# A change to a kernel

A Trainium2 kernel in raw Bass. Each change is traced through the code before it is run; then its result is given, and at the end why.

## The inputs

From the reference program:

~~~python
kernel_name = 'mk_sandwich_d1_jaxref_r4_19d24e'
~~~

The reference program's inputs, by name, type and shape:

~~~text
L0_attn_u: float32 [8, 512, 256]
L0_attn_in_proj_w: float32 [1024, 256]
L0_attn_out_proj_w: float32 [256, 512]
L0_attn_fwd_conv_w: float32 [512, 1, 4]
L0_attn_fwd_conv_b: float32 [512]
L0_attn_fwd_x_proj_w: float32 [96, 512]
L0_attn_fwd_dt_w: float32 [512, 64]
L0_attn_fwd_dt_b: float32 [512]
L0_attn_fwd_A_log: float32 [512, 16]
L0_attn_fwd_D: float32 [512]
L0_attn_bwd_conv_w: float32 [512, 1, 4]
L0_attn_bwd_conv_b: float32 [512]
L0_attn_bwd_x_proj_w: float32 [96, 512]
L0_attn_bwd_dt_w: float32 [512, 64]
L0_attn_bwd_dt_b: float32 [512]
L0_attn_bwd_A_log: float32 [512, 16]
L0_attn_bwd_D: float32 [512]
L0_ffn_w_gate: int32 [768, 256]
L0_ffn_w_up: int32 [768, 256]
L0_ffn_w_down: int32 [256, 768]
~~~

## The kernel

This version passes the check below. Parts that the changes do not touch are left out, as marked.

~~~python
from contextlib import ExitStack
import concourse.bass as bass
from concourse import mybir
F32 = mybir.dt.float32
I32 = mybir.dt.int32
ALU = mybir.AluOpType
ACT = mybir.ActivationFunctionType
P = 128
BATCH, L, D_MODEL = 8, 512, 256
D_INNER, N_STATE, DT_RANK, D_CONV = 512, 16, 64, 4
HIDDEN = 768
J = D_INNER // P
K_MODEL = D_MODEL // P
T = L // P
H = HIDDEN // P
PROJ = DT_RANK + 2 * N_STATE
BIAS_ROW = PROJ
PAD = D_CONV - 1
STEPS = 2 * N_STATE
SLOTS = STEPS * J
RING = 4
LN_EPS = 1e-5
SCALE = 1.0 / 127.0
A_LOG_MAX = 84.0
TAIL, HERE, NEXT = -1, 0, 1
def pieces():
    out = [(0, "gate", 0, TAIL, 0)]
    out += [(1 + 1 * t, "z", t, HERE, 1) for t in range(T)]
    out += [(6 + 2 * k, "gated_t", k, TAIL, 1) for k in range(J)]
    out += [(14 + 3 * h, "out_proj", h, TAIL, 1) for h in range(2)]
    out += [(21, "norm_x1", 0, TAIL, 0)]
    out += [(24 + 1 * k, "x1_t", k, TAIL, 1) for k in range(K_MODEL)]
    for i in range(H):
        out += [(27 + 3 * i, "gate_proj", i, TAIL, 1), (28 + 3 * i, "up_proj", i, TAIL, 1)]
    out += [(46 + 3 * h, "down_proj", h, TAIL, 1) for h in range(2)]
    out += [(36 + 7 * j, "dt_bwd", j, HERE, 1) for j in range(J)]
    out += [(61, "norm_in", 0, NEXT, 0)]
    out += [(64 + k, "x_t", k, NEXT, 1) for k in range(K_MODEL)]
    for j in range(J):
        out += [(67 + 8 * j, "in_proj", j, NEXT, 1), (70 + 8 * j, "conv_fwd", j, NEXT, 1),
                (71 + 8 * j, "conv_bwd", j, NEXT, 1)]
    out += [(98 + 2 * r, "x_proj", r, NEXT, 1) for r in range(2)]
    out += [(102 + r, "c_t", r, NEXT, 1) for r in range(2)]
    out += [(105 + 6 * j, "dt_fwd", j, NEXT, 1) for j in range(J)]
    out += [(107 + 6 * t, "d_term", t, NEXT, 1) for t in range(T)]
    return sorted(out, key=lambda x: x[0])
PIECES = pieces()
BY_SLOT = {s: [x[1:] for x in PIECES if x[0] == s] for s in range(SLOTS)}
PER_ITERATION = sum(x[4] for x in PIECES)
FILLS = {row: [x for x in PIECES if x[3] == row] for row in (TAIL, HERE, NEXT)}
N_TAIL = sum(x[4] for x in FILLS[TAIL])
N_NEXT = sum(x[4] for x in FILLS[NEXT])
assert PER_ITERATION % 2 == 0
class Row:
    def __init__(self, number, i=None, step=0):
        self.number, self.i, self.step = number, i, step
        self.parity = number % 2
    def __add__(self, n):
        return Row(self.number + n, self.i, self.step)
    def count(self, per, more):
        fixed = per * self.number + more
        if self.i is None:
            return fixed if fixed > 0 else None
        return self.i * (per * self.step) + fixed
    def last(self):
        return self.i is None and self.number == BATCH - 1
    def index(self):
        return self.number if self.i is None else self.i * self.step + self.number
def fill_number(row, name, arg):
    for at, x in enumerate(PIECES):
        if x[1:3] == (name, arg):
            break
    whose = x[3]
    before = sum(y[4] for y in PIECES[:at])
    it = row + (-whose)
    if it.i is None and it.number == -1:
        before = sum(y[4] for y in PIECES[:at] if y[3] == NEXT)
# ... lines 78 to 81 left out
        before = sum(y[4] for y in PIECES[:at] if y[3] == TAIL)
        return 0, N_NEXT + PER_ITERATION * BATCH - N_TAIL - N_NEXT + before
    if it.i is None and it.number == BATCH - 1:
        before = sum(y[4] for y in PIECES[:at] if y[3] != NEXT)
        return 0, N_NEXT + PER_ITERATION * it.number - N_TAIL + before
    return PER_ITERATION, N_NEXT - N_TAIL + before, it
class Fill:
    def __init__(self, row, name, arg):
        got = fill_number(row, name, arg)
        self.it = got[2] if len(got) == 3 else Row(0)
        self.per, self.more = got[0], got[1]
        number = self.more + self.per * self.it.number
        self.bank = number % 2
    def order(self):
        return self.per * self.it.number + self.more
    def filled(self):
        return self.it.count(self.per, self.more + 1)
    def emptied(self, after=1):
        fixed = self.more + self.per * self.it.number
        half = (fixed - self.bank) // 2 + after
        if self.it.i is None or self.per == 0:
            return half if half > 0 else None
        return self.it.i * (self.per * self.it.step // 2) + half
def wait(eng, semaphore, value):
    if value is not None:
        eng.wait_ge(semaphore, value)
def walk(eng, unit, piece, drain):
    def iteration(row, tail, following):
        for slot in range(SLOTS):
            unit(row, slot)
            for name, arg, whose, _ in BY_SLOT[slot]:
                if (whose != TAIL or tail) and (whose != NEXT or following):
                    piece(row + whose, name, arg)
        drain(row)
    for _, name, arg, whose, _ in PIECES:
        if whose == NEXT:
            piece(Row(0), name, arg)
    iteration(Row(0), False, True)
    with eng.Fori(0, (BATCH - 2) // 2) as i:
        iteration(Row(1, i, 2), True, True)
        iteration(Row(2, i, 2), True, True)
    iteration(Row(BATCH - 1), True, False)
    for _, name, arg, whose, _ in PIECES:
        if whose == TAIL:
            piece(Row(BATCH - 1), name, arg)
def build(nc, a, out):
    ctx = ExitStack()
    with ctx:
        def sb(name, shape, dt=F32):
            return ctx.enter_context(nc.sbuf_tensor(name, shape, dt))
        def sem(name):
            return ctx.enter_context(nc.semaphore(name))
        decay = ctx.enter_context(nc.psum_tensor("decay", [P, RING, L], F32))
        h_t = ctx.enter_context(nc.psum_tensor("h_t", [P, 2, D_INNER], F32))
        banks = ctx.enter_context(nc.psum_tensor("banks", [P, 2, 512], F32))
# ... lines 137 to 150 left out
        eps = sb("eps", [P, 1])
        marker = sb("marker", [P, 1])
        x = sb("x", [P, T, D_MODEL])
        x1 = sb("x1", [P, T, D_MODEL])
        normed = sb("normed", [P, T, D_MODEL])
        normed_t = sb("normed_t", [P, K_MODEL, L])
        stats = sb("stats", [P, T, 6])
        mean_var = sb("mean_var", [P, T, 2])
        log_var = sb("log_var", [P, T])
        rstd = sb("rstd", [P, T])
        x_in = sb("x_in", [P, 2, L + 2 * PAD])
        xc = sb("xc", [P, 2, J, L])
        proj = sb("proj", [PROJ + 1, 2, L])
        c_nat = sb("c_nat", [P, 2, 2, T, N_STATE])
        sp_e = sb("sp_e", [P, L])
        sp_log = sb("sp_log", [P, L])
        sp_w = sb("sp_w", [P, L])
        dt = sb("dt", [P, 2, J, L])
        dtx = sb("dtx", [P, 2, J, L])
        b_wide = sb("b_wide", [P, RING, L])
        drive = sb("drive", [P, RING, L])
# ... lines 172 to 175 left out
        gated_t = hidden[:, 0:J, :]
# ... lines 177 to 179 left out
        b_rows = nc.dram_tensor("b_rows", (2, 2, N_STATE, L), F32, kind="Internal").ap()
# ... lines 181 to 184 left out
        x_loaded, x1_loaded, out_stored = map(sem, ("x_loaded", "x1_loaded", "out_stored"))
# ... lines 186 to 189 left out
        b_stored = [sem(f"b_stored{r}") for r in range(2)]
        bank_filled = sem("bank_filled")
        bank_emptied = [sem(f"bank_emptied{k}") for k in range(2)]
        abs_made, exp_made, log_made, one_plus_made = map(sem, ("abs_made", "exp_made", "log_made", "one_plus_made"))
        dt_made, dtx_made = map(sem, ("dt_made", "dtx_made"))
        gated = sem("gated")
        sig_made = sem("sig_made")
        ln = {k: {e: sem(f"ln_{k}_{e}") for e in ("stats", "mean", "log", "rstd", "normed", "added")} for k in ("in", "attn", "x1", "ffn")}
        BANK = lambda f: banks[:, f.bank, :]
        def emptied(eng, row, *needs, free=None):
            for k in range(2):
                uses = [f for f in (Fill(row, name, arg) for name, arg in needs) if f.bank == k]
                if free is not None and free.bank == k:
                    wait(eng, bank_emptied[k], free.emptied(after=0))
                elif uses:
                    eng.wait_ge(bank_emptied[k], max(uses, key=Fill.order).emptied())
        block = ctx.enter_context(nc.Block())
        @block.sync
        def _(sp):
            def load_x(row):
                number = row.index()
                wait(sp, ln["in"]["normed"], row.count(1, 0))
                sp.dma_start(x[:, :, :], a["u"][bass.ds(number, 1)].rearrange("b (t p) d -> p (b t) d", p=P)).then_inc(x_loaded, 16)
            def load_x1(row):
                number = row.index()
                wait(sp, out_stored, row.count(32, 0))
                sp.dma_start(x1[:, :, :], a["u"][bass.ds(number, 1)].rearrange("b (t p) d -> p (b t) d", p=P)).then_inc(x1_loaded, 16)
            def load_b(row, step):
                r, n = divmod(step, N_STATE)
                if n == 0 and row.i is None:
                    sp.wait_ge(b_stored[r], row.count(16, 16))
                wait(sp, drive_made, row.count(SLOTS, J * (step - RING + 1)))
                sp.dma_start(b_wide[:, step % RING, :], b_rows[row.parity, r, n:n + 1, :].partition_broadcast(P)
                             ).then_inc(b_wide_loaded[step % RING], 16)
            sp.dma_start(x[:, :, :], a["u"][0:1].rearrange("b (t p) d -> p (b t) d", p=P)).then_inc(x_loaded, 16)
            sp.dma_start(w_in[:, :, :], a["in_proj_w"].rearrange("(k p) n -> p k n", p=P)).then_inc(w_in_loaded, 16)
            for r, d in enumerate(("fwd", "bwd")):
                sp.dma_start(w_xproj[:, r, :, :], a[f"{d}_x_proj_w"].rearrange("(j p) n -> p j n", p=P)).then_inc(w_rest_loaded, 16)
                sp.dma_start(w_dt[0:DT_RANK, r, :], a[f"{d}_dt_w"]).then_inc(w_rest_loaded, 16)
                sp.dma_start(w_dt[BIAS_ROW:BIAS_ROW + 1, r, :], a[f"{d}_dt_b"].rearrange("(o n) -> o n", o=1)).then_inc(w_rest_loaded, 16)
            sp.dma_start(w_out[:, :, :], a["out_proj_w"].rearrange("(j p) n -> p j n", p=P)).then_inc(w_rest_loaded, 16)
            def unit(row, slot):
                step, j = divmod(slot, J)
                if j == 0 and step == 0:
                    load_b(row, 0)
                    load_b(row, 1)
                    load_b(row, 2)
                if j == 0 and step + 3 < STEPS:
                    load_b(row, step + 3)
            def piece(row, name, arg):
                if name == "x_proj":
                    emptied(sp, row, ("x_proj", arg))
                    for k in range(RING):
                        wait(sp, b_wide_loaded[k], row.count(16 * STEPS // RING, -16 * STEPS // RING))
                    sp.dma_start(b_rows[row.parity, arg], proj[DT_RANK:DT_RANK + N_STATE, arg, :]).then_inc(b_stored[arg], 16)
                if name == "gate":
                    load_x1(row)
                if name == "z" and arg == 0 and not row.last():
                    load_x(row + 1)
                if name == "down_proj":
                    number = row.index()
                    sp.wait_ge(ln["ffn"]["added"], row.count(2, arg + 1))
                    sp.dma_start(out[bass.ds(number, 1), arg * 2 * P:(arg + 1) * 2 * P, :].rearrange("b (t p) d -> p (b t) d", p=P),
                                 x1[:, 2 * arg:2 * arg + 2, :]).then_inc(out_stored, 16)
            walk(sp, unit, piece, lambda row: None)
            sp.wait_ge(out_stored, 32 * BATCH)
        @block.gpsimd
        def _(pool):
            pool.memset(ident[:, :], 0.0).then_inc(ident_zeroed, 1)
            pool.wait_ge(ident_zeroed, 1)
            pool.affine_select(out=ident[:, :], in_=ident[:, :], compare_op=ALU.not_equal, fill=1.0, base=0,
                               pattern=[[-1, P]], channel_multiplier=1).then_inc(ident_made, 1)
            pool.memset(eps[:, :], LN_EPS)
            pool.memset(x_in[:, :, 0:PAD], 0.0)
            pool.memset(x_in[:, :, L + PAD:L + 2 * PAD], 0.0).then_inc(consts_made, 1)
            def unit(row, slot):
                step, j = divmod(slot, J)
                r = step // N_STATE
                if slot == SLOTS - RING * J and not row.last():
                    for k in range(2):
                        pool.wait_ge(b_stored[k], (row + 1).count(16, 16))
                if j == 0:
                    pool.wait_ge(b_wide_loaded[step % RING], row.count(16 * STEPS // RING, 16 * (step // RING + 1)))
                if step % N_STATE == 0:
                    pool.wait_ge(dtx_made, row.count(2 * J, J * r + j + 1))
                wait(pool, scan_made, row.count(SLOTS, slot + 1 - RING))
                pool.tensor_tensor(drive[:, slot % RING, :], dtx[:, r, j, :], b_wide[:, step % RING, :], ALU.mult).then_inc(drive_made, 1)
            def piece(row, name, arg):
                if name not in ("dt_fwd", "dt_bwd"):
                    return
                r = int(name == "dt_bwd")
                made = row.count(2 * J, J * r + arg + 1)
                emptied(pool, row, (name, arg))
                wait(pool, decay_made, row.count(SLOTS, -SLOTS + SLOTS // 2 * (r + 1) - J + arg + 1))
                pool.tensor_tensor(dt[:, r, arg, :], sp_log[:, :], sp_w[:, :], ALU.subtract).then_inc(dt_made, 1)
                wait(pool, drive_made, row.count(SLOTS, -SLOTS + SLOTS // 2 * (r + 1) - J + arg + 1))
                pool.wait_ge(dt_made, made)
                pool.tensor_tensor(dtx[:, r, arg, :], dt[:, r, arg, :], xc[:, r, arg, :], ALU.mult).then_inc(dtx_made, 1)
            walk(pool, unit, piece, lambda row: None)
        @block.scalar
        def _(act):
            for r, d in enumerate(("fwd", "bwd")):
# ... lines 292 to 294 left out
                act.dma_start(a_neg[:, r, :, :], a[f"{d}_A_log"].rearrange("(j p) n -> p j n", p=P)).then_inc(w_conv_loaded, 16)
            act.dma_start(gate_i32.rearrange("p (k n) -> p k n", k=K_MODEL), a["w_gate"].rearrange("(k p) n -> p k n", p=P)).then_inc(w_int_loaded, 16)
            act.dma_start(up_i32.rearrange("p (k n) -> p k n", k=K_MODEL), a["w_up"].rearrange("(k p) n -> p k n", p=P)).then_inc(w_int_loaded, 16)
            act.dma_start(down_i32.rearrange("p (i n) -> p i n", i=H), a["w_down"].rearrange("(i p) n -> p i n", p=P)).then_inc(w_int_loaded, 16)
            act.wait_ge(consts_made, 1)
            act.wait_ge(a_min, 1)
            act.activation(a_neg[:, :, :, :], a_neg[:, :, :, :], ACT.Exp).then_inc(a_exp, 1)
            def unit(row, slot):
                step, j = divmod(slot, J)
                r, n = divmod(step, N_STATE)
                if n == 0:
                    act.wait_ge(dt_made, row.count(2 * J, J * r + j + 1))
                if slot == 0 and row.i is None and row.number == 0:
                    act.wait_ge(a_made, 1)
                wait(act, scan_made, row.count(SLOTS, slot + 1 - RING))
                lo = 1 - r
                act.activation(decay[:, slot % RING, lo:lo + L - 1], dt[:, r, j, lo:lo + L - 1], ACT.Exp,
                               scale=a_neg[:, r, j, n:n + 1]).then_inc(decay_made, 1)
            def read_bank(row, name, arg):
                f = Fill(row, name, arg)
                act.wait_ge(bank_filled, f.filled())
                return f, bank_emptied[f.bank]
            def rstd_of(kind, count, tiles):
                act.wait_ge(ln[kind]["mean"], count)
                act.activation(log_var[:, tiles], mean_var[:, tiles, 1], ACT.Ln, bias=eps[:, 0:1]).then_inc(ln[kind]["log"], 1)
                act.wait_ge(ln[kind]["log"], count)
                act.activation(rstd[:, tiles], log_var[:, tiles], ACT.Exp, scale=-0.5).then_inc(ln[kind]["rstd"], 1)
            def piece(row, name, arg):
                if name in ("norm_in", "norm_x1"):
                    rstd_of(name[5:], row.count(1, 1), slice(0, T))
                elif name in ("out_proj", "down_proj"):
                    rstd_of("attn" if name == "out_proj" else "ffn", row.count(2, arg + 1), slice(2 * arg, 2 * arg + 2))
                elif name in ("x_t", "x1_t"):
                    f, done = read_bank(row, name, arg)
                    act.activation(normed_t[:, arg, :], BANK(f), ACT.Copy).then_inc(done, 1)
                elif name == "in_proj":
                    f, done = read_bank(row, name, arg)
                    act.activation(x_in[:, arg % 2, PAD:PAD + L], BANK(f), ACT.Copy).then_inc(done, 1)
                elif name in ("conv_fwd", "conv_bwd"):
                    r = int(name == "conv_bwd")
                    wait(act, dtx_made, row.count(2 * J, -J + J * r))
                    f, done = read_bank(row, name, arg)
                    act.activation(xc[:, r, arg, :], BANK(f), ACT.Silu, bias=b_conv[:, r, arg:arg + 1]).then_inc(done, 1)
                elif name == "x_proj":
                    wait(act, b_stored[arg], row.count(16, 0))
                    f, done = read_bank(row, name, arg)
                    act.activation(proj[0:PROJ, arg, :], banks[0:PROJ, f.bank, :], ACT.Copy).then_inc(done, 1)
                elif name == "c_t":
                    wait(act, acc_made, row.count(SLOTS, -SLOTS))
                    f, done = read_bank(row, name, arg)
                    act.activation(c_nat[:, row.parity, arg, :, :],
                                   banks[:, f.bank, 0:T * PROJ].rearrange("p (t c) -> p t c", t=T)[:, :, DT_RANK + N_STATE:PROJ],
                                   ACT.Copy).then_inc(done, 1)
                elif name == "d_term":
                    if row.i is None and row.number == 0:
                        act.wait_ge(int_cast, 1)
                    f, done = read_bank(row, name, arg)
                    act.activation(acc[:, row.parity, arg, :], BANK(f), ACT.Copy).then_inc(done, 1)
                elif name in ("dt_fwd", "dt_bwd"):
                    r = int(name == "dt_bwd")
                    made = row.count(2 * J, J * r + arg + 1)
                    wait(act, dt_made, row.count(2 * J, J * r + arg))
                    f, _ = read_bank(row, name, arg)
                    act.activation(sp_e[:, :], BANK(f), ACT.Abs).then_inc(abs_made, 1)
                    act.wait_ge(abs_made, made)
                    act.activation(sp_e[:, :], sp_e[:, :], ACT.Exp, scale=-1.0).then_inc(exp_made, 1)
                    act.wait_ge(exp_made, made)
                    act.activation(sp_w[:, :], sp_e[:, :], ACT.Copy, bias=1.0).then_inc(one_plus_made, 1)
                    act.activation(sp_log[:, :], sp_e[:, :], ACT.Ln, bias=1.0).then_inc(log_made, 1)
                elif name == "z":
                    wait(act, gated, row.count(T, 0))
                    f, done = read_bank(row, name, arg)
                    act.activation(z[:, arg, :], BANK(f), ACT.Silu).then_inc(done, 1)
                elif name == "gated_t":
                    f, done = read_bank(row, name, arg)
                    act.activation(gated_t[:, arg, :], BANK(f), ACT.Copy).then_inc(done, 1)
                elif name == "gate_proj":
                    f, done = read_bank(row, name, arg)
                    act.activation(hidden[:, arg, :], BANK(f), ACT.Silu, scale=SCALE).then_inc(done, 1)
            walk(act, unit, piece, lambda row: None)
        @block.tensor
        def _(pe):
            def fill_bank(row, name, arg, *needs):
                f = Fill(row, name, arg)
                emptied(pe, row, *needs, free=f)
                return f
            def transpose_step(row, step, t):
                number = J * step + t
                pe.wait_ge(scan_made, row.count(SLOTS, J * step + J))
                wait(pe, acc_made, row.count(SLOTS, number + 1 - 2))
                for j in range(J):
                    last = pe.transpose(h_t[:, number % 2, j * P:(j + 1) * P], h[:, step % 2, j, t * P:(t + 1) * P], ident[:, :])
                last.then_inc(h_t_made, 1)
            def unit(row, slot):
                step, j = divmod(slot, J)
                if step:
                    transpose_step(row, step - 1, j)
            def drain(row):
                for t in range(T):
                    transpose_step(row, STEPS - 1, t)
            pe.wait_ge(ident_made, 1)
            pe.wait_ge(consts_made, 1)
            pe.wait_ge(rows_made, 1)
            pe.wait_ge(w_in_loaded, 16)
            def piece(row, name, arg):
                if name in ("x_t", "x1_t"):
                    pe.wait_ge(ln["in" if name == "x_t" else "x1"]["normed"], row.count(1, 1))
                    f = fill_bank(row, name, arg)
                    for t in range(T):
# ... lines 404 to 408 left out
                elif name in ("conv_fwd", "conv_bwd"):
                    r = int(name == "conv_bwd")
                    if row.i is None and row.number == 0 and arg == 0:
                        pe.wait_ge(diag_made, 1)
                    f = fill_bank(row, name, arg, ("in_proj", arg))
                    for tap in range(D_CONV):
# ... lines 415 to 464 left out
                else:
                    return
                last.then_inc(bank_filled, 1)
            walk(pe, unit, piece, drain)
        @block.vector
        def _(dve):
            dve.memset(proj[BIAS_ROW:BIAS_ROW + 1, :, :], 1.0)
            dve.memset(w_dt[DT_RANK:PROJ, :, :], 0.0).then_inc(rows_made, 1)
            dve.wait_ge(w_conv_loaded, 16 * 8)
            dve.tensor_scalar(a_neg[:, :, :, :], a_neg[:, :, :, :], A_LOG_MAX, None, ALU.min).then_inc(a_min, 1)
            def weights():
                dve.wait_ge(ident_made, 1)
                for j in range(J):
                    for r in range(2):
                        for tap in range(D_CONV):
                            dve.tensor_scalar(conv_diag[:, r, j, tap, :], ident[:, :], w_conv[:, r, j, tap:tap + 1], None, ALU.mult)
                        last = dve.tensor_scalar(skip_diag[:, r, j, :], ident[:, :], w_skip[:, r, j:j + 1], None, ALU.mult)
                last.then_inc(diag_made, 1)
                dve.wait_ge(a_exp, 1)
                dve.tensor_scalar(a_neg[:, :, :, :], a_neg[:, :, :, :], -1.0, None, ALU.mult).then_inc(a_made, 1)
                dve.wait_ge(w_int_loaded, 16 * 3)
                flat = lambda w: w[:, :, :].rearrange("p a b -> p (a b)")
                dve.tensor_copy(flat(w_gate), gate_i32)
                dve.tensor_copy(flat(w_up), up_i32)
                dve.tensor_copy(flat(w_down), down_i32).then_inc(int_cast, 1)
# ... lines 490 to 503 left out
            def accumulate(row, step, t):
                r, n = divmod(step, N_STATE)
                number = J * step + t
                if n == 0:
                    emptied(dve, row, ("c_t", r), *([("d_term", t)] if step == 0 else []))
                dve.wait_ge(h_t_made, row.count(SLOTS, number + 1))
                if step:
                    dve.wait_ge(acc_made, row.count(SLOTS, number + 1 - T))
                dve.scalar_tensor_tensor(out=acc[:, row.parity, t, :], in0=h_t[:, number % 2, :], scalar=c_nat[:, row.parity, r, t, n:n + 1],
                                         in1=acc[:, row.parity, t, :], op0=ALU.mult, op1=ALU.add).then_inc(acc_made, 1)
            def unit(row, slot):
                step, j = divmod(slot, J)
                scan(row, slot)
                if step:
                    accumulate(row, step - 1, j)
            def drain(row):
                for t in range(T):
                    accumulate(row, STEPS - 1, t)
            def layernorm(kind, count, src, tiles):
                for k, t in enumerate(tiles):
                    last = dve.bn_stats(stats[:, t, :], src(k))
                last.then_inc(ln[kind]["stats"], 1)
                dve.wait_ge(ln[kind]["stats"], count)
                dve.memset(marker[:, :], 0.0)
                for t in tiles:
                    last = dve.bn_aggr(mean_var[:, t, :], stats[:, t, :])
                last.then_inc(ln[kind]["mean"], 1)
                dve.wait_ge(ln[kind]["rstd"], count)
                for k, t in enumerate(tiles):
                    last = dve.tensor_scalar(normed[:, t, :], src(k), mean_var[:, t, 0:1], rstd[:, t:t + 1], ALU.subtract, ALU.mult)
                return last
            def piece(row, name, arg):
                if name == "norm_in":
                    dve.wait_ge(x_loaded, row.count(16, 16))
                    if not (row.i is None and row.number == 0):
                        wait(dve, ln["ffn"]["added"], row.count(2, -2))
                    layernorm("in", row.count(1, 1), lambda t: x[:, t, :], range(T)).then_inc(ln["in"]["normed"], 1)
                    if row.i is None and row.number == 0:
                        weights()
                elif name == "d_term":
                    pass
                elif name in ("dt_fwd", "dt_bwd"):
                    r = int(name == "dt_bwd")
                    made = row.count(2 * J, J * r + arg + 1)
                    f = Fill(row, name, arg)
                    dve.wait_ge(one_plus_made, made)
                    dve.wait_ge(log_made, made)
                    dve.scalar_tensor_tensor(out=sp_w[:, :], in0=sp_w[:, :], scalar=1.0, in1=sp_e[:, :], op0=ALU.subtract, op1=ALU.subtract)
                    dve.scalar_tensor_tensor(out=sp_log[:, :], in0=BANK(f), scalar=0.0, in1=sp_log[:, :], op0=ALU.max, op1=ALU.add
                                             ).then_inc(bank_emptied[f.bank], 1)
                elif name == "gate":
                    emptied(dve, row, *[("z", t) for t in range(T)])
                    dve.wait_ge(acc_made, row.count(SLOTS, SLOTS))
                    for t in range(T):
                        dve.tensor_tensor(acc[:, row.parity, t, :], acc[:, row.parity, t, :], z[:, t, :], ALU.mult).then_inc(gated, 1)
                elif name in ("out_proj", "down_proj"):
                    kind = "attn" if name == "out_proj" else "ffn"
                    count = row.count(2, arg + 1)
                    tiles = range(2 * arg, 2 * arg + 2)
                    f = Fill(row, name, arg)
                    dve.wait_ge(bank_filled, f.filled())
                    layernorm(kind, count, lambda k: banks[:, f.bank, k * D_MODEL:(k + 1) * D_MODEL], tiles).then_inc(bank_emptied[f.bank], 1)
                    dve.wait_ge(bank_emptied[f.bank], f.emptied())
                    if name == "out_proj":
                        dve.wait_ge(x1_loaded, row.count(16, 16))
                    dve.tensor_tensor(x1[:, 2 * arg:2 * arg + 2, :], x1[:, 2 * arg:2 * arg + 2, :], normed[:, 2 * arg:2 * arg + 2, :], ALU.add
                                      ).then_inc(ln[kind]["added"], 1)
                elif name == "norm_x1":
                    dve.wait_ge(ln["attn"]["added"], row.count(2, 2))
                    layernorm("x1", row.count(1, 1), lambda t: x1[:, t, :], range(T)).then_inc(ln["x1"]["normed"], 1)
                elif name == "up_proj":
                    f = Fill(row, name, arg)
                    dve.wait_ge(bank_filled, f.filled())
                    emptied(dve, row, ("gate_proj", arg))
                    dve.scalar_tensor_tensor(out=hidden[:, arg, :], in0=BANK(f), scalar=SCALE * SCALE, in1=hidden[:, arg, :],
                                             op0=ALU.mult, op1=ALU.mult).then_inc(bank_emptied[f.bank], 1)
            walk(dve, unit, piece, drain)
_NAMES = {
    "u": "L0_attn_u", "in_proj_w": "L0_attn_in_proj_w", "out_proj_w": "L0_attn_out_proj_w",
    "fwd_conv_w": "L0_attn_fwd_conv_w", "fwd_conv_b": "L0_attn_fwd_conv_b", "fwd_x_proj_w": "L0_attn_fwd_x_proj_w",
# ... lines 584 to 588 left out
_TRANSPOSED = ("in_proj_w", "out_proj_w", "fwd_x_proj_w", "bwd_x_proj_w", "fwd_dt_w", "bwd_dt_w", "w_gate", "w_up", "w_down")
_CHANNELS = ("fwd_conv_w", "fwd_conv_b", "fwd_D", "bwd_conv_w", "bwd_conv_b", "bwd_D")
def kernel(**inputs):
# ... lines 592 to 597 left out
    for name, given in _NAMES.items():
# ... lines 599 to 605 left out
        args[name] = nc.dram_tensor(f"in_{name}", v.shape, _mybir.dt.from_np(v.dtype), kind="ExternalInput").ap()
    out = nc.dram_tensor("out", (BATCH, L, D_MODEL), _mybir.dt.float32, kind="ExternalOutput").ap()
# ... lines 608 to 611 left out
~~~

## The check

Each version is built for the chip and then run in the instruction-level simulator with its race detector on. The run must end, and the outputs must be finite and agree with the reference within bounds. A version can fail by a data race, a semaphore race, a deadlock, NaN or inf, wrong values, a read of memory that it has not written, or a refusal by the build. The simulator fills memory that was never written with NaN and refuses most reads of bytes that still belong to an earlier tile.

## Change 1, to the kernel above

~~~diff
--- before.py
+++ after.py
@@ -25,27 +25,47 @@
 TAIL, HERE, NEXT = -1, 0, 1
 def pieces():
     out = [(0, "gate", 0, TAIL, 0)]
-    out += [(1 + 1 * t, "z", t, HERE, 1) for t in range(T)]
-    out += [(6 + 2 * k, "gated_t", k, TAIL, 1) for k in range(J)]
-    out += [(14 + 3 * h, "out_proj", h, TAIL, 1) for h in range(2)]
-    out += [(21, "norm_x1", 0, TAIL, 0)]
-    out += [(24 + 1 * k, "x1_t", k, TAIL, 1) for k in range(K_MODEL)]
-    for i in range(H):
-        out += [(27 + 3 * i, "gate_proj", i, TAIL, 1), (28 + 3 * i, "up_proj", i, TAIL, 1)]
-    out += [(46 + 3 * h, "down_proj", h, TAIL, 1) for h in range(2)]
-    out += [(36 + 7 * j, "dt_bwd", j, HERE, 1) for j in range(J)]
-    out += [(61, "norm_in", 0, NEXT, 0)]
-    out += [(64 + k, "x_t", k, NEXT, 1) for k in range(K_MODEL)]
-    for j in range(J):
-        out += [(67 + 8 * j, "in_proj", j, NEXT, 1), (70 + 8 * j, "conv_fwd", j, NEXT, 1),
-                (71 + 8 * j, "conv_bwd", j, NEXT, 1)]
-    out += [(98 + 2 * r, "x_proj", r, NEXT, 1) for r in range(2)]
-    out += [(102 + r, "c_t", r, NEXT, 1) for r in range(2)]
-    out += [(105 + 6 * j, "dt_fwd", j, NEXT, 1) for j in range(J)]
-    out += [(107 + 6 * t, "d_term", t, NEXT, 1) for t in range(T)]
+    out += [(1 + 2 * t, "z", t, HERE, 1) for t in range(T)]
+    out += [(9 + 2 * k, "gated_t", k, TAIL, 1) for k in range(J)]
+    out += [((17, 23, 26, 33)[j], "dt_bwd", j, HERE, 1) for j in range(J)]
+    out += [(19 + 2 * h, "out_proj", h, TAIL, 1) for h in range(2)]
+    out += [(26, "norm_x1", 0, TAIL, 0)]
+    out += [(29 + 2 * k, "x1_t", k, TAIL, 1) for k in range(K_MODEL)]
+    for i in range(0, H, 2):
+        out += [(35 + 4 * i, "gate_proj", i, TAIL, 1), (37 + 4 * i, "gate_proj", i + 1, TAIL, 1),
+                (39 + 4 * i, "up_proj", i, TAIL, 1), (41 + 4 * i, "up_proj", i + 1, TAIL, 1)]
+    out += [(60 + 2 * h, "down_proj", h, TAIL, 1) for h in range(2)]
+    out += [(62, "norm_in", 0, NEXT, 0)]
+    out += [(67 + 2 * k, "x_t", k, NEXT, 1) for k in range(K_MODEL)]
+    out += [((70, 72, 78, 84)[j], "in_proj", j, NEXT, 1) for j in range(J)]
+    out += [((74, 80, 86, 90)[j], "conv_fwd", j, NEXT, 1) for j in range(J)]
+    out += [((76, 82, 88, 92)[j], "conv_bwd", j, NEXT, 1) for j in range(J)]
+    out += [(95 + 2 * r, "x_proj", r, NEXT, 1) for r in range(2)]
+    out += [(99 + 2 * r, "c_t", r, NEXT, 1) for r in range(2)]
+    out += [(103 + 5 * j, "dt_fwd", j, NEXT, 1) for j in range(J)]
+    out += [(105 + 5 * t, "d_term", t, NEXT, 1) for t in range(T)]
+    return sorted(out, key=lambda x: x[0])
+LAGS = {
+    "pe": [("", 0, {})],
+    "sp": [("", 3, {"gate": 0, "z": 0, "down_proj": 7})],
+    "act": [("", 2, {"z0": 4, "z2": 4, "conv_fwd": 4, "gate_proj0": 4, "gate_proj2": 4, "gate_proj4": 4,
+                     "out_proj": 4, "down_proj": 4})],
+    "dve": [("stats", 2, {"norm_x1": 0, "norm_in": 0}), ("", 2, {"gate": 0, "norm_in": 3, "norm_x1": 3, "dt_fwd": 5, "dt_bwd": 5,
+                                                                 "out_proj": 5, "down_proj": 5})],
+    "pool": [("", 6, {})],
+}
+LAYERNORMS = ("in", "attn", "x1", "ffn")
+STATS = ("norm_in", "norm_x1", "out_proj", "down_proj")
+def parts(engine):
+    out = []
+    for part, lag, by_name in LAGS[engine]:
+        for slot, name, arg, whose, _ in PIECES:
+            if part and name not in STATS:
+                continue
+            lag_here = by_name.get(f"{name}{arg}", by_name.get(name, lag))
+            out.append((min(slot + lag_here, SLOTS - 1), name, arg, whose, part))
     return sorted(out, key=lambda x: x[0])
 PIECES = pieces()
-BY_SLOT = {s: [x[1:] for x in PIECES if x[0] == s] for s in range(SLOTS)}
 PER_ITERATION = sum(x[4] for x in PIECES)
 FILLS = {row: [x for x in PIECES if x[3] == row] for row in (TAIL, HERE, NEXT)}
 N_TAIL = sum(x[4] for x in FILLS[TAIL])
@@ -105,25 +125,26 @@
 def wait(eng, semaphore, value):
     if value is not None:
         eng.wait_ge(semaphore, value)
-def walk(eng, unit, piece, drain):
+def walk(eng, engine, unit, piece, drain):
+    mine = parts(engine)
     def iteration(row, tail, following):
         for slot in range(SLOTS):
             unit(row, slot)
-            for name, arg, whose, _ in BY_SLOT[slot]:
+            for _, name, arg, whose, part in (x for x in mine if x[0] == slot):
                 if (whose != TAIL or tail) and (whose != NEXT or following):
-                    piece(row + whose, name, arg)
+                    piece(row + whose, name, arg, part)
         drain(row)
-    for _, name, arg, whose, _ in PIECES:
+    for _, name, arg, whose, part in mine:
         if whose == NEXT:
-            piece(Row(0), name, arg)
+            piece(Row(0), name, arg, part)
     iteration(Row(0), False, True)
     with eng.Fori(0, (BATCH - 2) // 2) as i:
         iteration(Row(1, i, 2), True, True)
         iteration(Row(2, i, 2), True, True)
     iteration(Row(BATCH - 1), True, False)
-    for _, name, arg, whose, _ in PIECES:
+    for _, name, arg, whose, part in mine:
         if whose == TAIL:
-            piece(Row(BATCH - 1), name, arg)
+            piece(Row(BATCH - 1), name, arg, part)
 def build(nc, a, out):
     ctx = ExitStack()
     with ctx:
@@ -155,9 +176,9 @@
         normed = sb("normed", [P, T, D_MODEL])
         normed_t = sb("normed_t", [P, K_MODEL, L])
         stats = sb("stats", [P, T, 6])
-        mean_var = sb("mean_var", [P, T, 2])
-        log_var = sb("log_var", [P, T])
-        rstd = sb("rstd", [P, T])
+        mean_vars = {k: sb(f"mean_var_{k}", [P, T, 2]) for k in LAYERNORMS}
+        log_vars = {k: sb(f"log_var_{k}", [P, T]) for k in LAYERNORMS}
+        rstds = {k: sb(f"rstd_{k}", [P, T]) for k in LAYERNORMS}
         x_in = sb("x_in", [P, 2, L + 2 * PAD])
         xc = sb("xc", [P, 2, J, L])
         proj = sb("proj", [PROJ + 1, 2, L])
@@ -194,7 +215,7 @@
         dt_made, dtx_made = map(sem, ("dt_made", "dtx_made"))
         gated = sem("gated")
         sig_made = sem("sig_made")
-        ln = {k: {e: sem(f"ln_{k}_{e}") for e in ("stats", "mean", "log", "rstd", "normed", "added")} for k in ("in", "attn", "x1", "ffn")}
+        ln = {k: {e: sem(f"ln_{k}_{e}") for e in ("stats", "mean", "log", "rstd", "normed", "added")} for k in LAYERNORMS}
         BANK = lambda f: banks[:, f.bank, :]
         def emptied(eng, row, *needs, free=None):
             for k in range(2):
@@ -236,7 +257,7 @@
                     load_b(row, 2)
                 if j == 0 and step + 3 < STEPS:
                     load_b(row, step + 3)
-            def piece(row, name, arg):
+            def piece(row, name, arg, part):
                 if name == "x_proj":
                     emptied(sp, row, ("x_proj", arg))
                     for k in range(RING):
@@ -251,7 +272,7 @@
                     sp.wait_ge(ln["ffn"]["added"], row.count(2, arg + 1))
                     sp.dma_start(out[bass.ds(number, 1), arg * 2 * P:(arg + 1) * 2 * P, :].rearrange("b (t p) d -> p (b t) d", p=P),
                                  x1[:, 2 * arg:2 * arg + 2, :]).then_inc(out_stored, 16)
-            walk(sp, unit, piece, lambda row: None)
+            walk(sp, "sp", unit, piece, lambda row: None)
             sp.wait_ge(out_stored, 32 * BATCH)
         @block.gpsimd
         def _(pool):
@@ -274,7 +295,7 @@
                     pool.wait_ge(dtx_made, row.count(2 * J, J * r + j + 1))
                 wait(pool, scan_made, row.count(SLOTS, slot + 1 - RING))
                 pool.tensor_tensor(drive[:, slot % RING, :], dtx[:, r, j, :], b_wide[:, step % RING, :], ALU.mult).then_inc(drive_made, 1)
-            def piece(row, name, arg):
+            def piece(row, name, arg, part):
                 if name not in ("dt_fwd", "dt_bwd"):
                     return
                 r = int(name == "dt_bwd")
@@ -285,7 +306,7 @@
                 wait(pool, drive_made, row.count(SLOTS, -SLOTS + SLOTS // 2 * (r + 1) - J + arg + 1))
                 pool.wait_ge(dt_made, made)
                 pool.tensor_tensor(dtx[:, r, arg, :], dt[:, r, arg, :], xc[:, r, arg, :], ALU.mult).then_inc(dtx_made, 1)
-            walk(pool, unit, piece, lambda row: None)
+            walk(pool, "pool", unit, piece, lambda row: None)
         @block.scalar
         def _(act):
             for r, d in enumerate(("fwd", "bwd")):
@@ -297,9 +318,16 @@
             act.dma_start(up_i32.rearrange("p (k n) -> p k n", k=K_MODEL), a["w_up"].rearrange("(k p) n -> p k n", p=P)).then_inc(w_int_loaded, 16)
             act.dma_start(down_i32.rearrange("p (i n) -> p i n", i=H), a["w_down"].rearrange("(i p) n -> p i n", p=P)).then_inc(w_int_loaded, 16)
             act.wait_ge(consts_made, 1)
+            act.preload_act_table_set("natural_log_exp_and_others")
             act.wait_ge(a_min, 1)
             act.activation(a_neg[:, :, :, :], a_neg[:, :, :, :], ACT.Exp).then_inc(a_exp, 1)
+            table = ["exp"]
+            def use_table(which):
+                if which == "exp" and table[0] != "exp":
+                    act.preload_act_table_set("natural_log_exp_and_others")
+                table[0] = which
             def unit(row, slot):
+                use_table("exp")
                 step, j = divmod(slot, J)
                 r, n = divmod(step, N_STATE)
                 if n == 0:
@@ -315,11 +343,12 @@
                 act.wait_ge(bank_filled, f.filled())
                 return f, bank_emptied[f.bank]
             def rstd_of(kind, count, tiles):
+                use_table("exp")
                 act.wait_ge(ln[kind]["mean"], count)
-                act.activation(log_var[:, tiles], mean_var[:, tiles, 1], ACT.Ln, bias=eps[:, 0:1]).then_inc(ln[kind]["log"], 1)
+                act.activation(log_vars[kind][:, tiles], mean_vars[kind][:, tiles, 1], ACT.Ln, bias=eps[:, 0:1]).then_inc(ln[kind]["log"], 1)
                 act.wait_ge(ln[kind]["log"], count)
-                act.activation(rstd[:, tiles], log_var[:, tiles], ACT.Exp, scale=-0.5).then_inc(ln[kind]["rstd"], 1)
-            def piece(row, name, arg):
+                act.activation(rstds[kind][:, tiles], log_vars[kind][:, tiles], ACT.Exp, scale=-0.5).then_inc(ln[kind]["rstd"], 1)
+            def piece(row, name, arg, part):
                 if name in ("norm_in", "norm_x1"):
                     rstd_of(name[5:], row.count(1, 1), slice(0, T))
                 elif name in ("out_proj", "down_proj"):
@@ -332,6 +361,7 @@
                     act.activation(x_in[:, arg % 2, PAD:PAD + L], BANK(f), ACT.Copy).then_inc(done, 1)
                 elif name in ("conv_fwd", "conv_bwd"):
                     r = int(name == "conv_bwd")
+                    use_table("silu")
                     wait(act, dtx_made, row.count(2 * J, -J + J * r))
                     f, done = read_bank(row, name, arg)
                     act.activation(xc[:, r, arg, :], BANK(f), ACT.Silu, bias=b_conv[:, r, arg:arg + 1]).then_inc(done, 1)
@@ -353,6 +383,7 @@
                 elif name in ("dt_fwd", "dt_bwd"):
                     r = int(name == "dt_bwd")
                     made = row.count(2 * J, J * r + arg + 1)
+                    use_table("exp")
                     wait(act, dt_made, row.count(2 * J, J * r + arg))
                     f, _ = read_bank(row, name, arg)
                     act.activation(sp_e[:, :], BANK(f), ACT.Abs).then_inc(abs_made, 1)
@@ -363,15 +394,17 @@
                     act.activation(sp_log[:, :], sp_e[:, :], ACT.Ln, bias=1.0).then_inc(log_made, 1)
                 elif name == "z":
                     wait(act, gated, row.count(T, 0))
+                    use_table("silu")
                     f, done = read_bank(row, name, arg)
                     act.activation(z[:, arg, :], BANK(f), ACT.Silu).then_inc(done, 1)
                 elif name == "gated_t":
                     f, done = read_bank(row, name, arg)
                     act.activation(gated_t[:, arg, :], BANK(f), ACT.Copy).then_inc(done, 1)
                 elif name == "gate_proj":
+                    use_table("silu")
                     f, done = read_bank(row, name, arg)
                     act.activation(hidden[:, arg, :], BANK(f), ACT.Silu, scale=SCALE).then_inc(done, 1)
-            walk(act, unit, piece, lambda row: None)
+            walk(act, "act", unit, piece, lambda row: None)
         @block.tensor
         def _(pe):
             def fill_bank(row, name, arg, *needs):
@@ -396,7 +429,7 @@
             pe.wait_ge(consts_made, 1)
             pe.wait_ge(rows_made, 1)
             pe.wait_ge(w_in_loaded, 16)
-            def piece(row, name, arg):
+            def piece(row, name, arg, part):
                 if name in ("x_t", "x1_t"):
                     pe.wait_ge(ln["in" if name == "x_t" else "x1"]["normed"], row.count(1, 1))
                     f = fill_bank(row, name, arg)
@@ -465,7 +498,7 @@
                 else:
                     return
                 last.then_inc(bank_filled, 1)
-            walk(pe, unit, piece, drain)
+            walk(pe, "pe", unit, piece, drain)
         @block.vector
         def _(dve):
             dve.memset(proj[BIAS_ROW:BIAS_ROW + 1, :, :], 1.0)
@@ -519,25 +552,28 @@
             def drain(row):
                 for t in range(T):
                     accumulate(row, STEPS - 1, t)
-            def layernorm(kind, count, src, tiles):
+            def moments(kind, count, src, tiles):
                 for k, t in enumerate(tiles):
                     last = dve.bn_stats(stats[:, t, :], src(k))
                 last.then_inc(ln[kind]["stats"], 1)
                 dve.wait_ge(ln[kind]["stats"], count)
                 dve.memset(marker[:, :], 0.0)
                 for t in tiles:
-                    last = dve.bn_aggr(mean_var[:, t, :], stats[:, t, :])
+                    last = dve.bn_aggr(mean_vars[kind][:, t, :], stats[:, t, :])
                 last.then_inc(ln[kind]["mean"], 1)
+            def normalise(kind, count, src, tiles):
                 dve.wait_ge(ln[kind]["rstd"], count)
                 for k, t in enumerate(tiles):
-                    last = dve.tensor_scalar(normed[:, t, :], src(k), mean_var[:, t, 0:1], rstd[:, t:t + 1], ALU.subtract, ALU.mult)
+                    last = dve.tensor_scalar(normed[:, t, :], src(k), mean_vars[kind][:, t, 0:1], rstds[kind][:, t:t + 1], ALU.subtract, ALU.mult)
                 return last
-            def piece(row, name, arg):
+            def piece(row, name, arg, part):
                 if name == "norm_in":
-                    dve.wait_ge(x_loaded, row.count(16, 16))
-                    if not (row.i is None and row.number == 0):
-                        wait(dve, ln["ffn"]["added"], row.count(2, -2))
-                    layernorm("in", row.count(1, 1), lambda t: x[:, t, :], range(T)).then_inc(ln["in"]["normed"], 1)
+                    if part == "stats":
+                        dve.wait_ge(x_loaded, row.count(16, 16))
+                        moments("in", row.count(1, 1), lambda t: x[:, t, :], range(T))
+                        return
+                    wait(dve, ln["ffn"]["added"], row.count(2, -2))
+                    normalise("in", row.count(1, 1), lambda t: x[:, t, :], range(T)).then_inc(ln["in"]["normed"], 1)
                     if row.i is None and row.number == 0:
                         weights()
                 elif name == "d_term":
@@ -561,23 +597,30 @@
                     count = row.count(2, arg + 1)
                     tiles = range(2 * arg, 2 * arg + 2)
                     f = Fill(row, name, arg)
-                    dve.wait_ge(bank_filled, f.filled())
-                    layernorm(kind, count, lambda k: banks[:, f.bank, k * D_MODEL:(k + 1) * D_MODEL], tiles).then_inc(bank_emptied[f.bank], 1)
+                    rows = lambda k: banks[:, f.bank, k * D_MODEL:(k + 1) * D_MODEL]
+                    if part == "stats":
+                        dve.wait_ge(bank_filled, f.filled())
+                        moments(kind, count, rows, tiles)
+                        return
+                    normalise(kind, count, rows, tiles).then_inc(bank_emptied[f.bank], 1)
                     dve.wait_ge(bank_emptied[f.bank], f.emptied())
                     if name == "out_proj":
                         dve.wait_ge(x1_loaded, row.count(16, 16))
                     dve.tensor_tensor(x1[:, 2 * arg:2 * arg + 2, :], x1[:, 2 * arg:2 * arg + 2, :], normed[:, 2 * arg:2 * arg + 2, :], ALU.add
                                       ).then_inc(ln[kind]["added"], 1)
                 elif name == "norm_x1":
-                    dve.wait_ge(ln["attn"]["added"], row.count(2, 2))
-                    layernorm("x1", row.count(1, 1), lambda t: x1[:, t, :], range(T)).then_inc(ln["x1"]["normed"], 1)
+                    if part == "stats":
+                        dve.wait_ge(ln["attn"]["added"], row.count(2, 2))
+                        moments("x1", row.count(1, 1), lambda t: x1[:, t, :], range(T))
+                        return
+                    normalise("x1", row.count(1, 1), lambda t: x1[:, t, :], range(T)).then_inc(ln["x1"]["normed"], 1)
                 elif name == "up_proj":
                     f = Fill(row, name, arg)
                     dve.wait_ge(bank_filled, f.filled())
                     emptied(dve, row, ("gate_proj", arg))
                     dve.scalar_tensor_tensor(out=hidden[:, arg, :], in0=BANK(f), scalar=SCALE * SCALE, in1=hidden[:, arg, :],
                                              op0=ALU.mult, op1=ALU.mult).then_inc(bank_emptied[f.bank], 1)
-            walk(dve, unit, piece, drain)
+            walk(dve, "dve", unit, piece, drain)
 _NAMES = {
     "u": "L0_attn_u", "in_proj_w": "L0_attn_in_proj_w", "out_proj_w": "L0_attn_out_proj_w",
     "fwd_conv_w": "L0_attn_fwd_conv_w", "fwd_conv_b": "L0_attn_fwd_conv_b", "fwd_x_proj_w": "L0_attn_fwd_x_proj_w",
~~~

### Trace

1. Hunks in order.
- `pieces()`: new slots for almost every piece. This changes the fill order of `banks`, `bank_filled` and `bank_emptied[0/1]`.
- `LAGS`, `parts()`: each engine shifts its pieces by a lag. DVE gets an extra "stats" part. `BY_SLOT` is removed.
- `walk` takes an engine name and iterates `parts(engine)`.
- `mean_vars`, `log_vars`, `rstds`: one tensor per layernorm kind, a few dozen bytes each.
- sp, pool, pe: signature changes only.
- act: `preload_act_table_set` and `use_table` are added, and `rstd_of` uses the per-kind tensors.
- dve: `layernorm` is split into `moments` and `normalise`, and the `norm_in` waits are rearranged.

2. Fill order per iteration, from the stable sort of `pieces()` (PE lag 0), with bank equal to order parity.
- z0..3 at 1, 3, 5, 7 (#0-3); gated_t0..3 at 9, 11, 13, 15 (#4-7).
- dt_bwd0 17 (#8), out_proj0 19 (#9), out_proj1 21 (#10), dt_bwd1 23 (#11), dt_bwd2 26 (#12).
- x1_t0 29 (#13), x1_t1 31 (#14), dt_bwd3 33 (#15).
- Each fill waits, through `free.emptied(after=0)`, for the fill two places earlier to be emptied.

3. Position of each emptier.
- ACT: z0 at 1+4=5, z1 at 5, z2 at 9, z3 at 9, gated_t0 at 11.
- PE z2 (slot 5) needs ACT z0 (slot 5).
- ACT's unit 5 waits `scan_made` slot+1−RING=2, which is scans up to slot 1.
- PE's `transpose_step(row, step-1, j)` at slot s waits for scans through the end of the previous step, and for `acc_made` number−1.
- At PE slot s, number = s−4, so `acc_made` ≥ s−5 is the accumulate that DVE runs at slot s−2.
- DVE's accumulate at slot s waits `h_t_made` for PE's unit s. So DVE cannot pass slot s until PE has finished all pieces of slot s−1.
- Consequence: a PE piece at slot p cannot depend on a DVE piece at slot ≥ p+1. The DVE piece must lie at slot ≤ p.

4. DVE positions for the banks it empties.
- dt_bwd0: 17+5=22.
- out_proj0: stats 21, normalise 24.
- out_proj1: stats 23, normalise 26.
- dt_bwd1: 28. dt_bwd2: 31. dt_bwd3: 38.
- norm_x1: stats 26, normalise 29.

5. Does each PE fill find its bank emptied in time?
- out_proj0 (#9, PE slot 19) needs #7, gated_t3, emptied by ACT at 17. ACT unit 17 needs only earlier scans, so this closes.
- out_proj1 (#10, PE slot 21) needs #8, dt_bwd0, emptied. ACT's dt piece discards its `done` (`f, _ = read_bank`). The increment comes from DVE's `scalar_tensor_tensor(out=sp_log...).then_inc(bank_emptied[f.bank], 1)`, which sits at DVE slot 22.
- In `iteration`, `unit(row, slot)` precedes the pieces of that slot. DVE unit 22 runs `scan(row, 22)`, then `accumulate(row, 4, 2)`.
- There number = 4·4+2 = 18, so it waits `dve.wait_ge(h_t_made, row.count(SLOTS, 19))`.
- The 19th transpose of the row is number 18, `transpose_step(row, 4, 2)`. PE issues it in its unit at slot 22 (step 5, j 2).
- PE reaches slot 22 only after its pieces at slot 21, and out_proj1 there waits on `bank_emptied`.

6. The out_proj branch of PE's `piece` is left out (lines 415 to 464). The printed `fill_bank` is the only place that waits for a bank to be free before a fill, and it does `emptied(pe, row, *needs, free=f)`, which waits `free.emptied(after=0)`.
- With fixed = 2·half + bank, `emptied(after=0)` returns half, the count of all earlier fills of that bank.
- Check for row 1, where `it` = Row(1), `more` = N_NEXT − N_TAIL + before.
- N_NEXT = 2+12+2+2+4+4 = 26. N_TAIL = 4+2+2+12+2 = 22. HERE = 8. PER = 56.
- out_proj1 has number 56+4+10 = 70: bank 0, half 35.
- dt_bwd0 has number 68: bank 0, and its emptying is the 35th increment of `bank_emptied[0]`.
- Consistency: the prologue holds 26 fills and iteration 0 holds 34, so iteration 1 starts at 60 = 56+4. This matches.
- Can another increment supply the 35th? Fills 0 to 66 on bank 0 give 34, and no later bank-0 fill exists until PE passes this wait.
- The cycle is therefore PE slot 21 → DVE piece at slot 22 → DVE unit 22 → PE unit 22. It is certain on every schedule once tail pieces are present, which is from row 1.

7. Does the prologue stop earlier?
- DVE's NEXT parts are: stats norm_in, normalise (with `weights()`), then dt_fwd.
- `wait(dve, added, row.count(2,-2))` gives None for row 0.
- ACT's order: conv_fwd0 at 74+4=78 ties with conv_bwd0 at 76+2=78. The stable sort keeps `PIECES` order, so fwd comes first. in_proj2 follows at 80.
- ACT's emptying order per bank stays the fill order.
- `x_in[:, arg % 2]`: in_proj2 overwrites half 0 after ACT has itself waited `bank_filled` for conv_bwd0, so PE's reads of it are done.
- dt_fwd j at 103+5j and d_term t at 105+5t alternate. Pool's `dt_made` gates ACT's next dt, and every dependency points backward. The prologue completes.

8. Row 0 (no TAIL pieces). Fills are z0-3 and dt_bwd at 17, 23, 26, 33, then x_t at 67.
- dt_bwd2 (PE 26) needs dt_bwd0, emptied by DVE at 22. dt_bwd3 (PE 33) needs dt_bwd1, emptied by DVE at 28. Both are in time.
- ACT dt_bwd2 at 28 waits `dt_made` from pool's dt_bwd1 at 29.
- Pool unit 29 needs scans through slot 25 and pool's piece needs DVE 28. DVE unit 28 needs drive 28 and, presumably, decay 28, which ACT issues before its piece. This passes narrowly. `scan` is partly left out.
- x_t0 at PE 67 needs `normed` from DVE at 65, which is in time.
- dt_fwd0: PE 103, DVE 108. The fill two later is dt_fwd1 at PE 108, and 108 ≤ 108 satisfies step 3.
- ACT dt_fwd1 at 110 waits for pool at 109, which is in time.
- d_term0 is emptied by ACT at 107 and d_term1 is filled at 110. The same spacing holds through dt_fwd3 (118, DVE 123).

9. Row 1 before slot 21.
- DVE `gate` at slot 0 waits on z of row 0 and on `acc_made` 128, both produced earlier.
- ACT z waits `gated` before overwriting `z`.
- sp's `load_x1` waits `out_stored` `count(32,0)`, which is None or zero here.
- PE z2 (5) needs ACT 5. gated_t0 (9) needs ACT z2 at 9, whose unit needs scans through 5. These close.
- DVE out_proj0 stats at 21 reads bank 1 after `bank_filled`. This closes.

10. Remaining places.
- `stats` is still shared between kinds, but only DVE touches it.
- Each per-kind tensor is written under its own name before it is read.
- On the builder's acceptance of `preload_act_table_set`, the Trainium skill does not say. The set name matches one it lists.
- The `table` state is tracked at trace time, and every slot's unit resets it to "exp".

11. Weighing.
- The cycle of steps 5 and 6 is certain in the first trip of the `Fori` loop. PE stalls at out_proj1 on `bank_emptied[0]` ≥ 35 while DVE stalls on `h_t_made` at slot 22.
- No race or bad read was found in the prologue, row 0 or row 1 before slot 21.
- A build refusal of the table preload is possible but rests on nothing printed.
- The forecast is a deadlock.

Verdict before the run: it deadlocks (chance of passing: 3 in 100).

### Result

The version deadlocked.

~~~text
DeadlockException: Deadlock detected!
simulate(): machine quiescent with 7 timeline(s) still parked — deadlock:
  Core 0: DVE waits for PE, PE waits for ACT, ACT waits for DVE.
  The program has branches, so an instruction said to be still to come may never run.
  Core 0: DVE is stuck at I-11357 (EventSemaphore, just before kernel.py:545): h_t_made (Sem120) is 146 and must be >= 147. PE I-6239 (Matmult, kernel.py:419) adds 1 on each pass of its loop, and PE is stuck in that loop at I-6436; 383 more instructions would add to it.
  Core 0: PE is stuck at I-6436 (EventSemaphore, just before kernel.py:485): bank_emptied0 (Sem129) is 34 and must be >= 35. ACT I-3099 (Activation, kernel.py:399) adds 1 on each pass of its loop, and ACT is stuck in that loop at I-3236; 81 more instructions would add to it.
  Core 0: ACT is stuck at I-3236 (Activation, kernel.py:348): ln_attn_mean (Sem146) is 1 and must be >= 2. DVE I-11349 (BNStatsAggregate, kernel.py:562) adds 1 on each pass of its loop, and DVE is stuck in that loop at I-11357; 7 more instructions would add to it.
  Core 0: PL is stuck at I-1059 (EventSemaphore, just before kernel.py:305): bank_emptied0 (Sem129) is 34 and must be >= 35. ACT I-3099 (Activation, kernel.py:399) adds 1 on each pass of its loop, and ACT is stuck in that loop at I-3236; 81 more instructions would add to it.
  Core 0: SP is stuck at I-201 (DMACopy, kernel.py:243): drive_made (Sem117) is 152 and must be >= 156. PL I-947 (TensorTensor, kernel.py:297) adds 1 on each pass of its loop, and PL is stuck in that loop at I-1059; 383 more instruc
~~~

## Trying a fix

Steps 5 and 6 hold: `h_t_made` 146 of 147 and `bank_emptied0` 34 of 35 are their pair. DVE lags must also precede `dt_bwd1` (23 against 24), `gate_proj1` (37 against 38), `norm_x1` stats (26, tied) and `norm_in` (65, before `down_proj1` at 67).

~~~diff
--- before.py
+++ after.py
@@ -51,6 +51,6 @@
     "act": [("", 2, {"z0": 4, "z2": 4, "conv_fwd": 4, "gate_proj0": 4, "gate_proj2": 4, "gate_proj4": 4,
                      "out_proj": 4, "down_proj": 4})],
-    "dve": [("stats", 2, {"norm_x1": 0, "norm_in": 0}), ("", 2, {"gate": 0, "norm_in": 3, "norm_x1": 3, "dt_fwd": 5, "dt_bwd": 5,
-                                                                 "out_proj": 5, "down_proj": 5})],
+    "dve": [("stats", 2, {"norm_x1": 0, "norm_in": 0}), ("", 2, {"gate": 0, "norm_in": 5, "norm_x1": 3, "dt_fwd": 5, "dt_bwd": 4,
+                                                                 "out_proj": 4, "down_proj": 5})],
     "pool": [("", 6, {})],
 }
~~~

DVE now empties `dt_bwd0` at 21, `out_proj0` at 23, `out_proj1` at 25 and `dt_bwd3` at 37, each no later than the PE fill that needs it. The `norm_x1` stats follow both additions, and `norm_in` follows `down_proj1` at 67, where the stable sort keeps that order. `x_t0` at 67 still closes. Several distances are exactly tight, and the left-out `scan` could hide a further wait, but every printed wait was recounted. Chance of passing: 84 in 100.

The patched version failed with a data race.

~~~text
RaceCondition: Single-core race (core 0)
WRITE(stats) without proper synchronization with prior op READ(stats) which is DVE instruction #538, but this WRITE is only synchronized with DVE instructions through #536.
Prior Instruction I-11837 : DVE BNStatsAggregate out=[dt.float32@mean_var_ffn_set:[[8, 128], [1, 2]]] in=[dt.float32@stats_set:[[24, 128], [1, 6]]] 
Current Instruction I-11842 : DVE BNStats wait:S[x_loaded]>=R[DVE_tmp_11839] out=[dt.float32@stats_set:[[24, 128], [1, 6]]] in=[dt.float32@x_set:[[1024, 128], [1, 256]]] 
~~~

### A second try, on top of the first

The first fault is gone; a race it hid now shows. Instruction #538 is the `bn_aggr` of `down_proj` 0, reading `stats`. The current one is the `bn_stats` of `norm_in`, writing `stats`, synchronised with DVE only through #536. The stats lags put both at slot 62: 60+2 and 62+0. `down_proj` comes first in the stable sort, and its `normalise`, with the `rstd` wait, is now separate at slot 65. Nothing between the two pieces waits for the `mean` increment; `x_loaded` and the `bn_stats` wait do not cover that aggregate. Splitting `layernorm` exposed the one buffer left shared. A repair must keep kinds off each other's statistics. One `stats` per kind does so without blocking DVE; the two halves within a kind use disjoint tiles. `marker` is covered by the next `bn_stats` wait.

~~~diff
--- before.py
+++ after.py
@@ -176,5 +176,5 @@
         normed = sb("normed", [P, T, D_MODEL])
         normed_t = sb("normed_t", [P, K_MODEL, L])
-        stats = sb("stats", [P, T, 6])
+        stats = {k: sb(f"stats_{k}", [P, T, 6]) for k in LAYERNORMS}
         mean_vars = {k: sb(f"mean_var_{k}", [P, T, 2]) for k in LAYERNORMS}
         log_vars = {k: sb(f"log_var_{k}", [P, T]) for k in LAYERNORMS}
@@ -555,10 +555,10 @@
             def moments(kind, count, src, tiles):
                 for k, t in enumerate(tiles):
-                    last = dve.bn_stats(stats[:, t, :], src(k))
+                    last = dve.bn_stats(stats[kind][:, t, :], src(k))
                 last.then_inc(ln[kind]["stats"], 1)
                 dve.wait_ge(ln[kind]["stats"], count)
                 dve.memset(marker[:, :], 0.0)
                 for t in tiles:
-                    last = dve.bn_aggr(mean_vars[kind][:, t, :], stats[:, t, :])
+                    last = dve.bn_aggr(mean_vars[kind][:, t, :], stats[kind][:, t, :])
                 last.then_inc(ln[kind]["mean"], 1)
             def normalise(kind, count, src, tiles):
~~~

The write and the read now fall in different tensors. A kind rewrites the same tiles only one batch row later, after many DVE waits that cover its old aggregate. The cost is three more tensors of 96 bytes per partition; the full SBUF total rests on left-out lines but is unlikely to be that close. No semaphore or order changes, so the deadlock stays closed. A race further into the loop remains the main risk. Chance of passing: 84 in 100.

The patched version passed the check.

The run confirms that the deadlock and the reported `stats` race are gone; neither a lag nor the split of `stats` was tested alone, and nothing was run on a chip. The patch cures both faults. `dt_bwd` and `out_proj` give up a slot of lag; `norm_in` gains two and meets `x_t` 0 at 67 without slack. "The one buffer left shared" is false: `normed` and `marker` are shared too. The SBUF total and `scan` were guesses at left-out lines.

## Why change 1 failed

Two rules decide the case, the first from the code and the second from the race message. First, a PE fill at slot p needs a bank that DVE empties to be free by a DVE piece at slot ≤ p. A DVE piece may likewise wait only for DVE pieces earlier in its own order. In the original kernel `BY_SLOT` gave every engine the same slot, so a bank was emptied in the slot of its fill and DVE kept the order of `PIECES`. The `out_proj` branch is not printed. By the code ACT at slot 25 and Pool at slot 23 are only stuck downstream.

Second, the race detector wants a DVE write ordered after an earlier DVE read of the same bytes by a wait or an explicit drain, not by queue order. The original `layernorm` waited for `rstd` in the same piece, which covers its `bn_aggr`, before any other kind wrote `stats`.

A chip would hang on the first fault too (not run): the Trainium skill's "Debugging Trainium Hangs" lists unsatisfiable semaphore waits as a cause of hangs.

The trace in hindsight. Step 3 set the rule, and steps 5 and 6 decided the case. Step 6 rested on the left-out `out_proj` branch calling `fill_bank`; PE's stall at 35 agrees with that. Step 8 guessed at `scan`; row 0 did complete. The doubt of step 10 about the table preload is settled: the build accepted it.

Step 10 also passed `stats` because only DVE touches it. That reason does not hold: the first try ended in a race between two DVE instructions on it.

The trace named no second fault and missed two later breaches of its own rule, at `dt_bwd` 1 and `gate_proj` 1, and two places where DVE would wait on itself, in `norm_x1` and `norm_in`. None of the four was run with only the first breach mended. The patched version has none of them: its `out_proj` adds run at DVE 23 and 25, `dt_bwd` 3 is emptied at 37, and `norm_in` sorts after `down_proj` 1 at 67.

To carry over. When a change gives engines different lags over a shared slot schedule with two alternating PSUM banks, list for each fill the slot at which the fill two places earlier is emptied and by which engine. Compare that slot with how far the per-slot waits let that engine run ahead of PE, in an iteration that holds all pieces. Then read each engine's sorted pieces in order: none may wait for a later one, and where a piece was split in two, look for a buffer that the wait now moved away used to protect.
